# A change to a kernel

A Trainium2 kernel in raw Bass. Each change is traced through the code before it is run; then its result is given, and at the end why.

## The inputs

From the reference program:

~~~python
kernel_name = 'mk_gnn_resnorm_d4_gnn_r8_53d14e'
~~~

The reference program's inputs, by name, type and shape:

~~~text
x: float32 [12500, 64]
src: int32 [200000]
dst: int32 [200000]
edge_attr_32: float32 [200000, 32]
edge_type_32: int32 [200000]
L0_gnn_W1_l: float32 [64, 64]
L0_gnn_b1: float32 [64]
L0_gnn_W1_r: float32 [64, 64]
L0_gnn_W2_l: float32 [64, 64]
L0_gnn_b2: float32 [64]
L0_gnn_W2_r: float32 [64, 64]
L2_gnn_relation_emb: float32 [32, 64]
L2_gnn_W: float32 [128, 64]
L3_gnn_W1: float32 [96, 64]
L3_gnn_b1: float32 [64]
L3_gnn_W2: float32 [64, 64]
L3_gnn_b2: float32 [64]
~~~

## The kernel

This version passes the check below. Parts that the changes do not touch are left out, as marked.

~~~python
from contextlib import ExitStack
import concourse.bass as bass
from concourse import mybir
ALU = mybir.AluOpType
ACT = mybir.ActivationFunctionType
AX = mybir.AxisListType.X
F32 = mybir.dt.float32
I32 = mybir.dt.int32
P = 128
NODES = 12500
EDGES = 200000
D = 64
EA = 32
REL = 32
NB = 100
ROWS = P * NB
PAD_NODE = 98 * P
G = 7
J = 1568
JG = J // G
T = (P * J + 99 * (P - 1)) // P
TG = T // G
BIG = 1.0e30
# ... lines 24 to 26 left out
class Chain:
    def __init__(self, eng, sem):
        self.eng, self.sem, self.n, self.loop = eng, sem, 0, 0
    def inc(self, ins):
        ins.then_inc(self.sem, 1)
        self.n += 1
    def wait(self):
        self.eng.wait_ge(self.sem, self.loop + self.n)
    def link(self, ins):
        self.inc(ins)
        self.wait()
    def enter(self, i, steps):
        self.loop, self.steps, self.at = i * steps, steps, self.n
    def leave(self, trips):
        assert self.n - self.at == self.steps, (self.n - self.at, self.steps)
        self.loop = 0
        self.n = self.at + self.steps * trips
def build(nc, A, out, debug=None):
    with ExitStack() as ctx:
        def sb(name, shape, dt=F32):
            return ctx.enter_context(nc.sbuf_tensor(name, shape, dt))
        def sem(name):
            return ctx.enter_context(nc.semaphore(name))
        def dram(name, shape, dt=F32):
            return nc.dram_tensor(name, shape, dt, kind="Internal").ap()
        NA = NB * D
        nodes = [sb(f"nodes{i}", [P, NB * (D + 1) if i == 3 else NA]) for i in range(5)]
        far = {o: sb(f"far_{o}", [P, T], I32) for o in "ds"}
        loc = {o: sb(f"loc_{o}", [P, T]) for o in "ds"}
        rel = sb("rel", [P, T])
        tblk_sb = sb("tblk", [33, TG * 8], I32)
        tblk = {"d": tblk_sb[0:1, :], "s": tblk_sb[32:33, :]}
        ident = sb("ident", [P, P])
        before = sb("before", [P, P])
        ones = sb("ones", [P, P])
        iota_n = sb("iota_n", [P, P])
        small = sb("small", [P, 8])
        cnt = sb("cnt", [P, NB])
        base = sb("base", [P, NB])
# ... lines 66 to 73 stand in the diff
        table = [dram(f"table{i}", [ROWS, 96 if i >= 2 else D]) for i in range(4)]
        s_const = sem("s_const")
        s_dma = sem("s_dma")
        dma_n = [0]
        s_v = sem("s_v")
        vn = [0]
        s_nop = sem("s_nop")
        s_scat = [sem(f"s_scat{h}") for h in range(2)]
        s_st = [sem(f"s_st{h}") for h in range(2)]
        s_ea = [sem(f"s_ea{h}") for h in range(2)]
        s_rd = [sem(f"s_rd{h}") for h in range(2)]
        s_cp = [sem(f"s_cp{h}") for h in range(2)]
        s_ac = [sem(f"s_ac{h}") for h in range(2)]
        s_pe = sem("s_pe")
        pen = [0]
        n_sort = {"ac": 0, "scat": 0, "st": 0, "rd": 0, "ea": 0}
        def pool_wait(pool, s, v):
            pool.wait_ge(s, v)
            pool.sem_inc(s_nop, 1)
        with nc.Block() as block:
            @block.gpsimd
            def _(pool):
                nc.gpsimd.iota(iota_n[:], pattern=[[1, P]], base=0, channel_multiplier=0,
                               allow_small_or_imprecise_dtypes=True).then_inc(s_const, 1)
                nc.gpsimd.memset(ident[:], 0.0).then_inc(s_const, 1)
                nc.gpsimd.memset(before[:], 0.0).then_inc(s_const, 1)
                nc.gpsimd.memset(ones[:], 1.0).then_inc(s_const, 1)
# ... lines 101 to 108 left out
        def sort(o):
            W = 2 + EA if o == "d" else 3
# ... lines 111 to 115 left out
            blkF, mask, scan, pos = view(1, 0), view(1, 1), view(1, 2), view(1, 3)
# ... lines 117 to 125 left out
            stage = [M[h][:, 0:G * W].rearrange("p (g w) -> p g w", w=W) if W <= 13 else
# ... lines 127 to 133 left out
            with nc.Block() as block:
                NFILL = TG // 6 + 1
                @block.sync
                def _(sp):
                    sp.dma_start(nearI, near_in).then_inc(s_dma, 16)
                    sp.dma_start(farI, far_in).then_inc(s_dma, 16)
                    if o == "s":
                        sp.dma_start(relI, A["typ"]).then_inc(s_dma, 16)
# ... lines 142 to 151 left out
                def _(pool):
                    pool.wait_ge(s_v, v0 + 1)
                    nc.gpsimd.iota(iota_t, pattern=[[1, T]], base=0, channel_multiplier=0,
                                   allow_small_or_imprecise_dtypes=True).then_inc(s_pe, 1)
                @block.vector
                def _(dve):
                    c = Chain(dve, s_v)
                    c.n = vn[0]
                    fr = fillI.rearrange("p (t w) -> p t w", w=W)
# ... lines 161 to 281 left out
                def _(pool):
                    with pool.Fori(0, TR, 1) as i:
                        for h in range(2):
                            pool_wait(pool, s_st[h], st0 + i + 1)
                            for k in range(G):
                                pool.indirect_dma_start(rec[:, :], bass.IndirectOffsetOnAxis(nidx[h][:, k:k + 1], 0),
                                                        stage[h][:, k, :], None).then_inc(s_scat[h], 16)
                    for h in range(2):
                        pool.wait_ge(s_scat[h], sc0 + 16 * G * TR)
# ... lines 291 to 295 left out
            CT = 49
# ... lines 297 to 300 left out
                def _(sp):
                    with sp.Fori(0, T // CT // 2, 1) as i:
                        for h in range(2):
                            sp.wait_ge(s_cp[h], cp0[0] + i * (PW) + 1)
                            sp.dma_start(buf[h], rv[:, bass.ds((2 * i + h) * (CT * W), CT * W)]).then_inc(s_rd[h], 16)
# ... lines 306 to 322 left out
        acc = nodes[3][:, 0:NB * (D + 1)].rearrange("p (b w) -> p b w", w=D + 1)
        X, H, Y, Z = (nodes[i][:, 0:NA].rearrange("p (b w) -> p b w", w=D) for i in (0, 1, 2, 4))
# ... lines 325 to 327 left out
        bias = {n: sb(f"b_{n}", [P, D]) for n in ("b0a", "b0b", "b3a")}
# ... lines 329 to 334 left out
        def node_linear(inA, scale, inB, w, bias_ap, relu, dst):
            K = P if inB is not None else D
            base_n = lin_n[0]
            R = NB // 4
            with nc.Block() as block:
                @block.vector
                def _(dve):
# ... lines 342 to 356 left out
                    def finish(i):
# ... lines 358 to 360 left out
                        if bias_ap is not None:
                            ins = nc.vector.tensor_tensor(dst[:, b4, :], src, bias_ap.unsqueeze(1).to_broadcast([P, 4, D]), ALU.add)
                        else:
                            ins = nc.vector.tensor_copy(dst[:, b4, :], src)
# ... lines 365 to 373 left out
                def _(pe):
                    def blocks(i, first):
# ... lines 376 to 378 left out
                        for k in range(4):
                            last = nc.tensor.transpose(ps[0][:, k * P:(k + 1) * P], ct[:, k, :], ident[:])
# ... lines 381 to 384 left out
                        for k in range(4):
                            last = nc.tensor.matmul(ps[2][:, k * D:(k + 1) * D], ctT[0:K, k * P:(k + 1) * P], w,
# ... lines 387 to 392 left out
                def _(act):
                    def copy(i, first):
                        act.wait_ge(s_lt, base_n + i + 1)
                        if not first:
                            act.wait_ge(s_lm, base_n + i)
                        nc.scalar.copy(ctT[0:K, :], ps[0][0:K, :]).then_inc(s_la, 1)
                    copy(0, True)
                    with act.Fori(1, R, 1) as i:
                        copy(i, False)
            lin_n[0] += R
        def vector_steps(f):
            with nc.Block() as block:
                @block.vector
                def _(dve):
                    c = Chain(dve, s_v)
                    c.n = vn[0]
                    f(c)
                    vn[0] = c.n
        def bc(v):
            return v[:, :].unsqueeze(2).to_broadcast([P, NB, D])
        s_sq = sem("s_sq")
        sq_n = [0]
        def root(v, r):
            with nc.Block() as block:
                @block.scalar
                def _(act):
                    nc.scalar.activation(r[:], v[:], ACT.Sqrt).then_inc(s_sq, 1)
                @block.vector
                def _(dve):
                    dve.wait_ge(s_sq, sq_n[0] + 1)
                    c = Chain(dve, s_v)
                    c.n = vn[0]
                    c.link(nc.vector.tensor_scalar(r[:], r[:], 1e-30, None, ALU.max))
                    c.link(nc.vector.reciprocal(nv[2][:], r[:]))
                    c.link(nc.vector.tensor_tensor(nv[2][:], v[:], nv[2][:], ALU.mult))
                    c.link(nc.vector.tensor_tensor(r[:], r[:], nv[2][:], ALU.add))
                    c.link(nc.vector.tensor_scalar(r[:], r[:], 0.5, None, ALU.mult))
                    vn[0] = c.n
            sq_n[0] += 1
        def layernorm(a, b, dst):
# ... lines 433 to 439 left out
            def scale(c):
                c.link(nc.vector.reciprocal(nv[1][:], nv[1][:]))
                c.link(nc.vector.tensor_tensor(dst, a, bc(nv[1]), ALU.mult))
            vector_steps(moments)
            root(nv[0], nv[1])
            vector_steps(scale)
        def l2norm(a, b, dst):
            def squares(c):
                c.link(nc.vector.tensor_tensor(b, a, a, ALU.mult))
                c.link(nc.vector.tensor_reduce(nv[0][:], b, AX, ALU.add))
            def scale(c):
                c.link(nc.vector.tensor_scalar(nv[1][:], nv[1][:], EPS_L2, None, ALU.max))
                c.link(nc.vector.reciprocal(nv[1][:], nv[1][:]))
                c.link(nc.vector.tensor_tensor(dst, a, bc(nv[1]), ALU.mult))
            vector_steps(squares)
            root(nv[0], nv[1])
            vector_steps(scale)
        def store_table(tab, parts):
            with nc.Block() as block:
                @block.sync
                def _(sp):
                    tv = tab.rearrange("(p b) w -> p b w", p=P)
                    for src, lo, hi in parts:
                        sp.dma_start(tv[:, :, lo:hi], src).then_inc(s_dma, 16)
# ... lines 464 to 470 stand in the diff
        iota_b = iota_n[:, :].unsqueeze(1).to_broadcast([P, G, P])
        def tile_blocks(engine, o, g):
            return nc.values_load_multi_w_load_instructions(
                tblk[o][:, bass.ds(g * 8, G)], engines=[engine], min_val=0, max_val=NB - 1,
                skip_runtime_bounds_check_because="a tile's block is a count of buckets minus one")[1]
        def stage_indices(act, o, i, h, first):
            g = 2 * i + h
            if not first:
                act.wait_ge(s_grp, n_g[0] + 2 * i + h - 1)
            nc.scalar.copy(nidx[h][:], far[o][:, bass.ds(g * G, G)]).then_inc(s_ix[h], 1)
        def gather_rows(pool, s_ga, tab, i, h, stride, w):
            pool_wait(pool, s_ix[h], n_ix[0] + i + 1)
            for k in range(G):
                pool.indirect_dma_start(M[h][:, k * stride:k * stride + w], None, tab[:, :],
                                        bass.IndirectOffsetOnAxis(nidx[h][:, k:k + 1], 0)).then_inc(s_ga[h], 16)
        def onehot(dve, o, i, h, first):
            g = 2 * i + h
            if not first:
                dve.wait_ge(s_grp, n_g[0] + 2 * i + h - 1)
            near = loc[o][:, bass.ds(g * G, G)].unsqueeze(2).to_broadcast([P, G, P])
            nc.vector.tensor_tensor(S[h][:].rearrange("p (g n) -> p g n", g=G), iota_b, near,
                                    ALU.is_equal).then_inc(s_oh, 1)
        def add_tiles(dve, o, i, h, bank):
            g = 2 * i + h
            blk = tile_blocks(mybir.EngineType.DVE, o, g)
            dve.wait_ge(s_grp, n_g[0] + g + 1)
            for k in range(G):
                a = acc[:, bass.ds(blk[k], 1), :]
                nc.vector.tensor_tensor(a, a, bank[:, k * 65:(k + 1) * 65].unsqueeze(1), ALU.add).then_inc(s_add, 1)
                dve.wait_ge(s_add, (n_acc[0] + g) * G + k + 1)
            dve.sem_inc(s_acc, 1)
        def seg_pass(o, tab):
            s_ga = ga[n_pass[0]]
            with nc.Block() as block:
                @block.scalar
                def _(act):
                    for h in range(2):
                        stage_indices(act, o, 0, h, True)
                    with act.Fori(1, R, 1) as i:
                        for h in range(2):
                            stage_indices(act, o, i, h, False)
                @block.gpsimd
                def _(pool):
                    with pool.Fori(0, R, 1) as i:
                        for h in range(2):
                            gather_rows(pool, s_ga, tab, i, h, 65, D)
                    for h in range(2):
                        pool.wait_ge(s_ga[h], 16 * G * R)
                @block.vector
                def _(dve):
                    onehot(dve, o, 0, 0, True)
                    onehot(dve, o, 0, 1, True)
                    add_tiles(dve, o, 0, 0, ps[0])
                    with dve.Fori(1, R, 1) as i:
                        onehot(dve, o, i, 0, False)
                        add_tiles(dve, o, i - 1, 1, ps[1])
                        onehot(dve, o, i, 1, False)
                        add_tiles(dve, o, i, 0, ps[0])
                    add_tiles(dve, o, R - 1, 1, ps[1])
                @block.tensor
                def _(pe):
                    def group(i, h, first):
                        g = 2 * i + h
                        pe.wait_ge(s_oh, n_g[0] + g + 1)
                        if not first:
                            pe.wait_ge(s_acc, n_acc[0] + g - 1)
                        pe.wait_ge(s_ga[h], 16 * G * (i + 1))
                        for k in range(G):
                            last = nc.tensor.matmul(ps[h][:, k * 65:(k + 1) * 65], S[h][:, k * P:(k + 1) * P],
                                                    M[h][:, k * 65:(k + 1) * 65], start=True, stop=True)
                        last.then_inc(s_grp, 1)
# ... lines 542 to 557 left out
        with nc.Block() as block:
            @block.sync
            def _(sp):
                sp.dma_start(X, A["x"].rearrange("(b p) w -> p b w", p=P)).then_inc(s_dma, 16)
                for n in wts:
                    sp.dma_start(wts[n][:], A[n]).then_inc(s_dma, 16)
                for n in bias:
                    sp.dma_start(bias[n][:], A[n].partition_broadcast(P)).then_inc(s_dma, 16)
                sp.wait_ge(s_dma, dma_n[0] + 16 * (1 + len(wts) + len(bias)))
# ... lines 567 to 583 left out
        vector_steps(lambda c: c.link(nc.vector.tensor_tensor(Y, Y, X, ALU.add)))
        layernorm(Y, H, X)
        if debug != "l0":
            def l1_start(c):
                c.inc(nc.vector.tensor_copy(Y, X))
                c.inc(nc.vector.tensor_copy(H, X))
                c.link(nc.vector.tensor_tensor(Z, X, bc(dinv), ALU.mult))
                clear_acc(c)
            vector_steps(l1_start)
            for layer in range(3):
                store_table(table[layer % 2], [(Z, 0, D)])
                seg_pass("s", table[layer % 2])
                def l1_step(c):
                    c.link(nc.vector.tensor_tensor(acc[:, :, 0:D], acc[:, :, 0:D], bc(dinv), ALU.mult))
                    c.link(nc.vector.tensor_tensor(H, acc[:, :, 0:D], H, ALU.add))
                def l1_next(c):
                    c.inc(nc.vector.tensor_tensor(Y, Y, H, ALU.add))
                    c.link(nc.vector.tensor_tensor(Z, H, bc(dinv), ALU.mult))
                    clear_acc(c)
                vector_steps(l1_step)
                l2norm(H, Z, H)
                vector_steps(l1_next)
            def l1_end(c):
# ... lines 607 to 770 stand in the diff
        with nc.Block() as block:
            @block.tensor
            def _(pe):
                nc.tensor.matmul(ps[0][0:D, 0:REL], wts["WT"][:, 0:D], wts["relT"][:], start=True, stop=True)
                nc.tensor.matmul(ps[0][0:D, REL:2 * REL], wts["WT"][:, D:2 * D], wts["relT"][:], start=True,
                                 stop=True).then_inc(s_pe, 1)
            @block.vector
            def _(dve):
                dve.wait_ge(s_pe, pen[0] + 1)
                nc.vector.tensor_copy(pq_w[:], ps[0][0:D, 0:2 * REL]).then_inc(s_v, 1)
                dve.wait_ge(s_v, vn[0] + 1)
        pen[0] += 1
        vn[0] += 1
# ... lines 784 to 800 stand in the diff
                c.link(nc.vector.tensor_tensor(Z, acc[:, :, 0:D], bc(nv[0]), ALU.mult))
                c.link(nc.vector.tensor_tensor(Y, Y, Z, ALU.add))
            vector_steps(hop_sum)
# ... lines 804 to 809 stand in the diff
        eb = [M[0][:, h * EW:(h + 1) * EW] for h in range(2)]
        eT, hT, uc = V[0], ST[1][0:D + 1, :], M[1][:, 0:G * D]
        q3 = {n: sem("s_m_" + n) for n in ("eb", "eb1", "st", "stc", "uc", "h", "hc", "m", "mc")}
        s_eb = [q3["eb"], q3["eb1"]]
        def edge_mlp_pass(U):
            q = q3
            rv = rec_d.rearrange("(p t) w -> p (t w)", p=P)
            WR = 2 + EA
            with nc.Block() as block:
                @block.sync
                def _(sp):
                    def load(i, h, first):
                        g = 2 * i + h
                        if not first:
                            sp.wait_ge(q["st"], g - 1)
                        sp.dma_start(eb[h], rv[:, bass.ds(g * (G * WR), G * WR)]).then_inc(s_eb[h], 16)
                    for h in range(2):
                        load(0, h, True)
                    with sp.Fori(1, R, 1) as i:
                        for h in range(2):
                            load(i, h, False)
                @block.vector
                def _(dve):
                    onehot(dve, "d", 0, 0, True)
                    onehot(dve, "d", 0, 1, True)
                    add_tiles(dve, "d", 0, 0, ps[7])
                    with dve.Fori(1, R, 1) as i:
                        onehot(dve, "d", i, 0, False)
                        add_tiles(dve, "d", i - 1, 1, ps[7])
                        onehot(dve, "d", i, 1, False)
                        add_tiles(dve, "d", i, 0, ps[7])
                    add_tiles(dve, "d", R - 1, 1, ps[7])
                @block.scalar
                def _(act):
                    def group(i, h, first):
                        g = 2 * i + h
                        blk = tile_blocks(mybir.EngineType.Activation, "d", g)
                        if not first:
                            act.wait_ge(q["h"], g)
                        for k in range(G):
                            nc.scalar.copy(uc[:, k * D:(k + 1) * D].unsqueeze(1),
                                           U[:, bass.ds(blk[k], 1), :]).then_inc(q["uc"], 1)
                        act.wait_ge(q["st"], g + 1)
                        nc.scalar.copy(ST[0][:, 0:512], ps[0][:, 0:512]).then_inc(q["stc"], 1)
                        nc.scalar.copy(ST[0][:, 512:G * P], ps[1][:, 0:G * P - 512]).then_inc(q["stc"], 1)
                        nc.scalar.copy(eT[0:EA, 0:512], ps[2][0:EA, 0:512]).then_inc(q["stc"], 1)
                        nc.scalar.copy(eT[0:EA, 512:G * P], ps[3][0:EA, 0:G * P - 512]).then_inc(q["stc"], 1)
# ... lines 857 to 862 left out
                        if not first:
                            act.wait_ge(s_grp, n_g[0] + g)
# ... lines 865 to 873 left out
                def _(pe):
                    def group(i, h, first):
# ... lines 876 to 883 left out
                        for k in range(G):
                            last = nc.tensor.transpose(ps[2 + k // 4][0:EA, (k % 4) * P:(k % 4 + 1) * P],
# ... lines 886 to 891 left out
                        for k in range(G):
# ... lines 893 to 895 left out
                            last = nc.tensor.matmul(o_ap, wts["w3b"][:], eT[0:EA, k * P:(k + 1) * P],
# ... lines 897 to 901 left out
                        for k in range(G):
                            last = nc.tensor.matmul(ps[6][:, k * D:(k + 1) * D], hT[:, k * P:(k + 1) * P],
# ... lines 904 to 908 left out
                        for k in range(G):
                            last = nc.tensor.matmul(ps[7][:, k * 65:(k + 1) * 65], S[h][:, k * P:(k + 1) * P],
# ... lines 911 to 932 left out
            def _(sp):
                sp.dma_start(out[0:97 * P, :].rearrange("(b p) w -> p b w", p=P), X[:, 0:97, :]).then_inc(s_dma, 16)
                sp.dma_start(out[97 * P:NODES, :], X[0:NODES - 97 * P, 97, :]).then_inc(s_dma, 16)
                sp.wait_ge(s_dma, dma_n[0] + 32)
# ... lines 937 to 970 left out
~~~

## The check

Each version is built for the chip and then run in the instruction-level simulator with its race detector on. The run must end, and the outputs must be finite and agree with the reference within bounds. A version can fail by a data race, a semaphore race, a deadlock, NaN or inf, wrong values, a read of memory that it has not written, or a refusal by the build. The simulator fills memory that was never written with NaN and refuses most reads of bytes that still belong to an earlier tile.

## Change 1, to the kernel above

~~~diff
--- before.py
+++ after.py
@@ -66,8 +66,12 @@
         S = [sb(f"S{h}", [P, G * P]) for h in range(2)]
         ST = [sb(f"ST{h}", [P, G * P]) for h in range(2)]
         M = [sb(f"M{h}", [P, G * 96]) for h in range(2)]
+        spare = [nodes[0][:, k * (G * P):(k + 1) * (G * P)] for k in range(7)]
+        S4 = [S[0][:], S[1][:], spare[0], spare[1]]
+        ST4 = [ST[0][:], ST[1][:], spare[2], spare[3]]
+        M4 = [M[0][:], M[1][:], spare[4][:, 0:G * 96], spare[5][:, 0:G * 96]]
         M2 = [sb(f"M2{h}", [P, G * 65]) for h in range(2)]
-        nidx = [sb(f"nidx{h}", [P, G], I32) for h in range(2)]
+        nidx = [sb(f"nidx{h}", [P, G], I32) for h in range(4)]
         ps = [ctx.enter_context(nc.psum_tensor(f"ps{i}", [P, 512], F32)) for i in range(8)]
         rec_d = dram("rec_d", [P * T, 2 + EA])
         rec_s = dram("rec_s", [P * T, 3])
@@ -464,7 +468,7 @@
                     sp.wait_ge(s_dma, dma_n[0] + 16 * len(parts))
             dma_n[0] += 16 * len(parts)
         s_ix = [sem(f"s_ix{h}") for h in range(2)]
-        ga = [[sem(f"s_ga{n}_{h}") for h in range(2)] for n in range(7)]
+        ga = [[sem(f"s_ga{n}_{h}") for h in range(2)] for n in range(5)]
         s_oh, s_grp, s_acc, s_add = sem("s_oh"), sem("s_grp"), sem("s_acc"), sem("s_add")
         n_ix, n_pass, n_g, n_acc = [0], [0], [0], [0]
         R = TG // 2
@@ -607,164 +611,228 @@
                 c.link(nc.vector.scalar_tensor_tensor(out=Y, in0=Y, scalar=0.25, in1=X, op0=ALU.mult, op1=ALU.add))
             vector_steps(l1_end)
             layernorm(Y, H, X)
-        V = [sb(f"V{h}", [P, G * P]) for h in range(1)] * 2
+        V = [sb("V0", [P, G * P])[:], spare[6]]
         ty = sb("ty", [P, G * REL])
-        sc = sb("sc", [P, G])
-        ex = sb("ex", [P, G])
+        sc = [sb(f"sc{h}", [P, G]) for h in range(2)]
         mt = sb("mt", [P, G])
-        mn = sb("mn", [P, G])
-        fac = sb("fac", [P, 2 * G])
-        mx = sb("mx", [P, NB])
-        s_at = {n: sem("s_at_" + n) for n in ("st", "stc", "pe", "neg", "v", "vt", "mt", "me", "arg", "ex", "w", "agg",
-                                              "d", "f", "own", "done")}
-        n_at = [0]
-        OWN = 11 + 5 * G
-        def attention_pass(tab, PQ):
-            s_ga = ga[n_pass[0]]
+        run = [sb(f"run{h}", [P, G + 1]) for h in range(2)]
+        fac = [sb(f"fac{h}", [P, G]) for h in range(2)]
+        fresh = far["d"][:].bitcast(F32)
+        s_at = {n: sem("s_at_" + n) for n in ("st", "stc", "p", "mask", "v", "vt", "max", "me", "arg", "ex", "w", "agg",
+                                              "fac", "own", "acc")}
+        n_at = [0, 0]
+        SL = 4
+        ga4 = [[sem(f"s_gb{n}_{h}") for h in range(SL)] for n in range(2)]
+        s_ix4 = [sem(f"s_iy{h}") for h in range(SL)]
+        def need(eng, s, v):
+            if not isinstance(v, int) or v > 0:
+                eng.wait_ge(s, v)
+        def schedule(eng, step, extra, enter=None, leave=None):
+            for t in range(2):
+                step(t, t % SL, t // SL)
+            LOOPS = (TG - 2) // SL - 1
+            with eng.Fori(0, LOOPS, 1) as i:
+                if enter:
+                    enter(i)
+                for u in range(SL):
+                    step(i * SL + (2 + u), (2 + u) % SL, i + (2 + u) // SL)
+            if leave:
+                leave(LOOPS)
+            for t in range(2 + SL * LOOPS, TG + extra):
+                step(t, t % SL, t // SL)
+        def there(t, lo=0, hi=TG):
+            return not isinstance(t, int) or lo <= t < hi
+        def attention_pass(hop, tab, Pn):
+            s_ga = ga4[hop]
             q = s_at
-            b0 = n_at[0]
+            b0, own0 = n_at
+            ix0 = [hop * len(range(u, TG, SL)) for u in range(SL)]
             with nc.Block() as block:
                 @block.gpsimd
                 def _(pool):
-                    with pool.Fori(0, R, 1) as i:
-                        for h in range(2):
-                            gather_rows(pool, s_ga, tab, i, h, 96, 96)
-                    for h in range(2):
-                        pool.wait_ge(s_ga[h], 16 * G * R)
+                    def step(t, u, turn):
+                        pool_wait(pool, s_ix4[u], ix0[u] + turn + 1)
+                        for k in range(G):
+                            pool.indirect_dma_start(M4[u][:, k * 96:(k + 1) * 96], None, tab[:, :],
+                                                    bass.IndirectOffsetOnAxis(nidx[u][:, k:k + 1], 0)
+                                                    ).then_inc(s_ga[u], 16)
+                    schedule(pool, step, 0)
+                    for u in range(SL):
+                        pool.wait_ge(s_ga[u], 16 * G * len(range(u, TG, SL)))
                 @block.scalar
                 def _(act):
-                    def group(i, h, first):
-                        g = 2 * i + h
-                        act.wait_ge(s_oh, n_g[0] + g + 1)
-                        if not (first and h == 0):
-                            act.wait_ge(q["vt"], b0 + g)
-                        nc.scalar.activation(V[h][:], S[h][:], ACT.Copy, bias=-BIG, scale=BIG).then_inc(q["neg"], 1)
-                        act.wait_ge(q["st"], b0 + g + 1)
-                        nc.scalar.copy(ST[h][:, 0:512], ps[0][:, 0:512]).then_inc(q["stc"], 1)
-                        nc.scalar.copy(ST[h][:, 512:G * P], ps[1][:, 0:G * P - 512]).then_inc(q["stc"], 1)
-                        act.wait_ge(q["arg"], b0 + g + 1)
-                        nc.scalar.activation(ex[:], sc[:], ACT.Exp).then_inc(q["ex"], 1)
-                        act.wait_ge(q["d"], b0 + g + 1)
-                        nc.scalar.activation(fac[:], fac[:], ACT.Exp).then_inc(q["f"], 1)
-                    for h in range(2):
-                        stage_indices(act, "s", 0, h, True)
-                    for h in range(2):
-                        group(0, h, True)
-                    with act.Fori(1, R, 1) as i:
-                        for h in range(2):
-                            stage_indices(act, "s", i, h, False)
-                            group(i, h, False)
+                    def stage(g, u):
+                        need(act, q["w"], b0 + g - SL + 1 if not isinstance(g, int) or g >= SL else 0)
+                        nc.scalar.copy(nidx[u][:], far["s"][:, bass.ds(g * G, G)]).then_inc(s_ix4[u], 1)
+                    def step(t, u, turn):
+                        v = (u + 3) % SL
+                        w = (u + 1) % SL
+                        if there(t + 1):
+                            act.wait_ge(q["st"], b0 + t + 2)
+                            nc.scalar.copy(ST4[w][:, 0:512], ps[0][:, 0:512]).then_inc(q["stc"], 1)
+                            nc.scalar.copy(ST4[w][:, 512:G * P], ps[1][:, 0:G * P - 512]).then_inc(q["stc"], 1)
+                            act.wait_ge(s_oh, n_g[0] + t + 2)
+                            if there(t - 1):
+                                act.wait_ge(q["vt"], b0 + t)
+                            nc.scalar.activation(V[w % 2], S4[w], ACT.Copy, bias=-BIG,
+                                                 scale=BIG).then_inc(q["mask"], 1)
+                        if there(t - 1):
+                            act.wait_ge(q["max"], b0 + t)
+                            nc.scalar.activation(fac[v % 2][:], fac[v % 2][:], ACT.Exp).then_inc(q["fac"], 1)
+                            act.wait_ge(q["arg"], b0 + t)
+                            if there(t - 3):
+                                act.wait_ge(s_grp, n_g[0] + t - 2)
+                            Wv = M2[v % 2][:, 0:G * 65].rearrange("p (g w) -> p g w", w=65)
+                            nc.scalar.activation(Wv[:, :, D], sc[v % 2][:], ACT.Exp).then_inc(q["ex"], 1)
+                            act.wait_ge(q["ex"], b0 + t)
+                            for k in range(G):
+                                ins = nc.scalar.activation(Wv[:, k, 0:D], M4[v][:, k * 96:k * 96 + D], ACT.Copy,
+                                                           scale=Wv[:, k, D:D + 1])
+                            ins.then_inc(q["w"], 1)
+                            if there(t + 3):
+                                stage(t + 3, v)
+                    def stage_first(act):
+                        act.wait_ge(q["st"], b0 + 1)
+                        nc.scalar.copy(ST4[0][:, 0:512], ps[0][:, 0:512]).then_inc(q["stc"], 1)
+                        nc.scalar.copy(ST4[0][:, 512:G * P], ps[1][:, 0:G * P - 512]).then_inc(q["stc"], 1)
+                        act.wait_ge(s_oh, n_g[0] + 1)
+                        nc.scalar.activation(V[0], S4[0], ACT.Copy, bias=-BIG, scale=BIG).then_inc(q["mask"], 1)
+                    for g in range(3):
+                        stage(g, g)
+                    stage_first(act)
+                    schedule(act, step, 1)
                 @block.tensor
                 def _(pe):
-                    def group(i, h, first):
-                        g = 2 * i + h
-                        blk = tile_blocks(mybir.EngineType.PE, "s", g)
+                    def turn_onehots(g, u):
                         pe.wait_ge(s_oh, n_g[0] + g + 1)
-                        if not (first and h == 0):
-                            pe.wait_ge(q["stc"], 2 * (b0 + g))
+                        need(pe, q["stc"], 2 * (b0 + g))
                         for k in range(G):
                             last = nc.tensor.transpose(ps[k // 4][:, (k % 4) * P:(k % 4 + 1) * P],
-                                                       S[h][:, k * P:(k + 1) * P], ident[:])
+                                                       S4[u][:, k * P:(k + 1) * P], ident[:])
                         last.then_inc(q["st"], 1)
+                    def near_part(g, u):
+                        blk = tile_blocks(mybir.EngineType.PE, "s", g)
                         pe.wait_ge(q["stc"], 2 * (b0 + g + 1))
-                        if not (first and h == 0):
-                            pe.wait_ge(q["arg"], b0 + g)
+                        if there(g - 2):
+                            pe.wait_ge(q["v"], b0 + g - 1)
                         for k in range(G):
-                            last = nc.tensor.matmul(ps[4][:, k * REL:(k + 1) * REL], ST[h][:, k * P:(k + 1) * P],
-                                                    PQ[:, bass.ds(blk[k], 1), 0:REL], start=True, stop=True)
-                        last.then_inc(q["pe"], 1)
-                        pe.wait_ge(q["v"], b0 + g + 1)
-                        for k in range(G):
-                            last = nc.tensor.transpose(ps[2 + k // 4][:, (k % 4) * P:(k % 4 + 1) * P],
-                                                       V[h][:, k * P:(k + 1) * P], ident[:])
-                        last.then_inc(q["vt"], 1)
-                        pe.wait_ge(q["mt"], b0 + g + 1)
-                        for k in range(G):
-                            last = nc.tensor.matmul(ps[4][:, 256 + k:257 + k], ST[h][:, k * P:(k + 1) * P],
-                                                    mt[:, k:k + 1], start=True, stop=True)
-                        last.then_inc(q["me"], 1)
-                        pe.wait_ge(q["w"], b0 + g + 1)
-                        for k in range(G):
-                            last = nc.tensor.matmul(ps[5][:, k * 65:(k + 1) * 65], S[h][:, k * P:(k + 1) * P],
-                                                    M2[h][:, k * 65:(k + 1) * 65], start=True, stop=True)
-                        last.then_inc(s_grp, 1)
-                    for h in range(2):
-                        group(0, h, True)
-                    with pe.Fori(1, R, 1) as i:
-                        for h in range(2):
-                            group(i, h, False)
+                            c0 = (u % 2) * (G * REL) + k * REL
+                            last = nc.tensor.matmul(ps[4][:, c0:c0 + REL], ST4[u][:, k * P:(k + 1) * P],
+                                                    Pn[:, bass.ds(blk[k], 1), 0:REL], start=True, stop=True)
+                        last.then_inc(q["p"], 1)
+                    def step(t, u, turn):
+                        v, w = (u + 3) % SL, (u + 1) % SL
+                        if there(t + 1):
+                            turn_onehots(t + 1, w)
+                        if there(t - 1):
+                            pe.wait_ge(q["max"], b0 + t)
+                            for k in range(G):
+                                c0 = (v % 2) * 8 + k
+                                last = nc.tensor.matmul(ps[5][:, c0:c0 + 1], ST4[v][:, k * P:(k + 1) * P],
+                                                        run[v % 2][:, k + 1:k + 2], start=True, stop=True)
+                            last.then_inc(q["me"], 1)
+                        if there(t + 1):
+                            near_part(t + 1, w)
+                        if there(t):
+                            pe.wait_ge(q["v"], b0 + t + 1)
+                            for k in range(G):
+                                last = nc.tensor.transpose(ps[2 + k // 4][:, (k % 4) * P:(k % 4 + 1) * P],
+                                                           V[u % 2][:, k * P:(k + 1) * P], ident[:])
+                            last.then_inc(q["vt"], 1)
+                        if there(t - 1):
+                            pe.wait_ge(q["w"], b0 + t)
+                            if there(t - 3):
+                                pe.wait_ge(q["acc"], b0 + t - 2)
+                            for k in range(G):
+                                last = nc.tensor.matmul(ps[6 + v % 2][:, k * 65:(k + 1) * 65],
+                                                        S4[v][:, k * P:(k + 1) * P],
+                                                        M2[v % 2][:, k * 65:(k + 1) * 65], start=True, stop=True)
+                            last.then_inc(s_grp, 1)
+                    turn_onehots(0, 0)
+                    near_part(0, 0)
+                    schedule(pe, step, 1)
                 @block.vector
                 def _(dve):
                     c = Chain(dve, q["own"])
-                    own0 = b0 * OWN
-                    def group(i, h, first):
-                        g = 2 * i + h
-                        c.loop, c.n = own0 + g * OWN, 0
-                        blk = tile_blocks(mybir.EngineType.DVE, "s", g)
-                        Mv = M[h][:, 0:G * 96].rearrange("p (g w) -> p g w", w=96)
+                    c.n = own0
+                    def onehot4(g, u):
+                        if there(g - SL):
+                            dve.wait_ge(s_grp, n_g[0] + g - SL + 1)
+                            dve.wait_ge(q["mask"], b0 + g - SL + 1)
+                        near = loc["s"][:, bass.ds(g * G, G)].unsqueeze(2).to_broadcast([P, G, P])
+                        nc.vector.tensor_tensor(S4[u].rearrange("p (g n) -> p g n", g=G), iota_b, near,
+                                                ALU.is_equal).then_inc(s_oh, 1)
+                    def scores(g, u, turn):
+                        Mv = M4[u].rearrange("p (g w) -> p g w", w=96)
                         tv = ty[:].rearrange("p (g r) -> p g r", r=REL)
-                        Wv = M2[h][:, 0:G * 65].rearrange("p (g w) -> p g w", w=65)
+                        uv = V2[:].rearrange("p (g r) -> p g r", r=REL)
                         one = [P, G, REL]
-                        col = bass.ds(g * G, G)
-                        c.link(nc.vector.tensor_tensor(tv, iota_n[:, 0:REL].unsqueeze(1).to_broadcast(one),
-                                                       rel[:, col].unsqueeze(2).to_broadcast(one), ALU.is_equal))
-                        dve.wait_ge(s_ga[h], 16 * G * (i + 1))
-                        dve.wait_ge(q["pe"], b0 + g + 1)
-                        u = V2[:, 0:G * REL].rearrange("p (g r) -> p g r", r=REL)
-                        c.link(nc.vector.tensor_tensor(u, Mv[:, :, D:D + REL],
-                                                       ps[4][:, 0:G * REL].rearrange("p (g r) -> p g r", r=REL), ALU.add))
-                        c.link(nc.vector.tensor_tensor(u, u, tv, ALU.mult))
-                        c.link(nc.vector.tensor_reduce(sc[:], u, AX, ALU.add))
-                        c.link(nc.vector.scalar_tensor_tensor(out=sc[:], in0=sc[:], scalar=0.2, in1=sc[:],
+                        c.inc(nc.vector.tensor_tensor(tv, iota_n[:, 0:REL].unsqueeze(1).to_broadcast(one),
+                                                      rel[:, bass.ds(g * G, G)].unsqueeze(2).to_broadcast(one),
+                                                      ALU.is_equal))
+                        dve.wait_ge(s_ga[u], 16 * G * (turn + 1))
+                        dve.wait_ge(q["p"], b0 + g + 1)
+                        c0 = (u % 2) * (G * REL)
+                        c.link(nc.vector.tensor_tensor(uv, Mv[:, :, D:D + REL],
+                                                       ps[4][:, c0:c0 + G * REL].rearrange("p (g r) -> p g r", r=REL),
+                                                       ALU.add))
+                        c.link(nc.vector.tensor_tensor(uv, uv, tv, ALU.mult))
+                        s1 = sc[u % 2]
+                        if there(g - 2):
+                            dve.wait_ge(q["ex"], b0 + g - 1)
+                        c.link(nc.vector.tensor_reduce(s1[:], uv, AX, ALU.add))
+                        c.link(nc.vector.scalar_tensor_tensor(out=s1[:], in0=s1[:], scalar=0.2, in1=s1[:],
                                                               op0=ALU.mult, op1=ALU.max))
-                        dve.wait_ge(q["neg"], b0 + g + 1)
-                        Vv = V[h][:].rearrange("p (g n) -> p g n", n=P)
-                        nc.vector.tensor_tensor(Vv, Vv, sc[:].unsqueeze(2).to_broadcast([P, G, P]),
+                        dve.wait_ge(q["mask"], b0 + g + 1)
+                        Vv = V[u % 2].rearrange("p (g n) -> p g n", n=P)
+                        nc.vector.tensor_tensor(Vv, Vv, s1[:].unsqueeze(2).to_broadcast([P, G, P]),
                                                 ALU.add).then_inc(q["v"], 1)
+                    def maxima(g, u):
+                        new, old = run[u % 2], run[1 - u % 2]
                         dve.wait_ge(q["vt"], b0 + g + 1)
+                        c.inc(nc.vector.tensor_copy(new[:, 0:1], old[:, G:G + 1]))
                         c.inc(nc.vector.tensor_reduce(mt[:, 0:4], ps[2][:, 0:512].rearrange("p (g n) -> p g n", n=P),
                                                       AX, ALU.max))
                         c.link(nc.vector.tensor_reduce(mt[:, 4:G], ps[3][:, 0:3 * P].rearrange("p (g n) -> p g n", n=P),
                                                        AX, ALU.max))
-                        dve.sem_inc(q["mt"], 1)
+                        fr = fresh[:, bass.ds(g * G, G)]
+                        c.link(nc.vector.tensor_tensor_scan(new[:, 1:G + 1], fr, mt[:], new[:, 0:1], ALU.add, ALU.max))
+                        if there(g - 2):
+                            dve.wait_ge(q["acc"], b0 + g - 1)
+                        c.link(nc.vector.tensor_tensor(fac[u % 2][:], new[:, 0:G], fr, ALU.add))
+                        nc.vector.tensor_tensor(fac[u % 2][:], fac[u % 2][:], new[:, 1:G + 1],
+                                                ALU.subtract).then_inc(q["max"], 1)
+                    def exponents(g, u):
+                        s1 = sc[u % 2]
                         dve.wait_ge(q["me"], b0 + g + 1)
-                        c.link(nc.vector.tensor_tensor(sc[:], sc[:], ps[4][:, 256:256 + G], ALU.subtract))
-                        nc.vector.tensor_scalar(sc[:], sc[:], 0.0, None, ALU.min).then_inc(q["arg"], 1)
-                        for k in range(G):
-                            m = mx[:, bass.ds(blk[k], 1)]
-                            c.inc(nc.vector.tensor_scalar(fac[:, k:k + 1], m, 0.0, None, ALU.add))
-                            c.link(nc.vector.tensor_tensor(mn[:, k:k + 1], m, mt[:, k:k + 1], ALU.max))
-                            c.link(nc.vector.tensor_scalar(m, mn[:, k:k + 1], 0.0, None, ALU.add))
-                        c.link(nc.vector.tensor_tensor(fac[:, 0:G], fac[:, 0:G], mn[:], ALU.subtract))
-                        c.link(nc.vector.tensor_tensor(fac[:, G:2 * G], mt[:], mn[:], ALU.subtract))
-                        dve.sem_inc(q["d"], 1)
-                        dve.wait_ge(q["ex"], b0 + g + 1)
-                        c.inc(nc.vector.tensor_copy(Wv[:, :, D], ex[:]))
-                        nc.vector.tensor_tensor(Wv[:, :, 0:D], Mv[:, :, 0:D],
-                                                ex[:].unsqueeze(2).to_broadcast([P, G, D]), ALU.mult).then_inc(q["w"], 1)
-                        c.wait()
-                        dve.wait_ge(q["w"], b0 + g + 1)
-                        dve.sem_inc(q["done"], 1)
-                        dve.wait_ge(q["f"], b0 + g + 1)
+                        c.link(nc.vector.tensor_tensor(s1[:], s1[:], ps[5][:, (u % 2) * 8:(u % 2) * 8 + G],
+                                                       ALU.subtract))
+                        nc.vector.tensor_scalar(s1[:], s1[:], 0.0, None, ALU.min).then_inc(q["arg"], 1)
+                    def accumulate(g, u):
+                        blk = tile_blocks(mybir.EngineType.DVE, "s", g)
+                        dve.wait_ge(q["fac"], b0 + g + 1)
                         dve.wait_ge(s_grp, n_g[0] + g + 1)
                         for k in range(G):
                             a = acc[:, bass.ds(blk[k], 1), :]
-                            w = ps[5][:, k * 65:(k + 1) * 65].unsqueeze(1)
-                            c.link(nc.vector.tensor_scalar(a, a, fac[:, k:k + 1], None, ALU.mult))
-                            c.link(nc.vector.scalar_tensor_tensor(out=a, in0=w, scalar=fac[:, G + k:G + k + 1], in1=a,
-                                                                  op0=ALU.mult, op1=ALU.add))
-                        assert c.n == OWN, c.n
-                    onehot(dve, "s", 0, 0, True)
-                    onehot(dve, "s", 0, 1, True)
-                    group(0, 0, True)
-                    with dve.Fori(1, R, 1) as i:
-                        onehot(dve, "s", i, 0, False)
-                        group(i - 1, 1, False)
-                        onehot(dve, "s", i, 1, False)
-                        group(i, 0, False)
-                    group(R - 1, 1, False)
-            n_ix[0] += R
-            n_pass[0] += 1
+                            c.link(nc.vector.scalar_tensor_tensor(
+                                out=a, in0=a, scalar=fac[u % 2][:, k:k + 1],
+                                in1=ps[6 + u % 2][:, k * 65:(k + 1) * 65].unsqueeze(1), op0=ALU.mult, op1=ALU.add))
+                        dve.sem_inc(q["acc"], 1)
+                    def step(t, u, turn):
+                        if there(t + 1):
+                            onehot4(t + 1, (u + 1) % SL)
+                        if there(t - 1):
+                            maxima(t - 1, (u + 3) % SL)
+                        if there(t):
+                            scores(t, u, turn)
+                        if there(t - 1):
+                            exponents(t - 1, (u + 3) % SL)
+                        if there(t - 2):
+                            accumulate(t - 2, (u + 2) % SL)
+                    steps = SL * (1 + 4 + 3 + 2 + 1 + G)
+                    onehot4(0, 0)
+                    schedule(dve, step, 2, lambda i: c.enter(i, steps), lambda n: c.leave(n))
+                    n_at[1] = c.n
             n_g[0] += TG
             n_at[0] += TG
         V2 = sb("V2", [P, G * REL])
@@ -784,17 +852,36 @@
         def l2_start(c):
             c.inc(nc.vector.tensor_copy(Y, X))
             c.inc(nc.vector.tensor_copy(H, X))
-            c.wait()
+            row = nodes[4][0:1, 0:T]
+            c.link(nc.vector.tensor_copy(row.rearrange("p (g w) -> p g w", w=G),
+                                         tblk["s"].rearrange("p (g w) -> p g w", w=8)[:, :, 0:G]))
+            c.link(nc.vector.tensor_tensor(nodes[4][0:1, T + 1:2 * T], row[:, 1:T], row[:, 0:T - 1], ALU.not_equal))
+            c.link(nc.vector.memset(nodes[4][0:1, T:T + 1], 1.0))
         vector_steps(l2_start)
+        with nc.Block() as block:
+            CH = 476
+            @block.tensor
+            def _(pe):
+                for n, k in enumerate(range(0, T, CH)):
+                    w = min(CH, T - k)
+                    nc.tensor.matmul(ps[n][:, 0:w], ones[0:1, :], nodes[4][0:1, T + k:T + k + w], start=True,
+                                     stop=True).then_inc(s_pe, 1)
+            @block.vector
+            def _(dve):
+                for n, k in enumerate(range(0, T, CH)):
+                    w = min(CH, T - k)
+                    dve.wait_ge(s_pe, pen[0] + n + 1)
+                    nc.vector.tensor_scalar(fresh[:, k:k + w], ps[n][:, 0:w], -BIG, None, ALU.mult)
+        pen[0] += 4
         for hop in range(2):
             node_linear(Y, None, None, pq_w[:], None, False, Z)
             t2 = table[2 + hop]
             store_table(t2, [(Y, 0, D), (Z[:, :, REL:2 * REL], D, D + REL)])
             def hop_start(c):
                 clear_acc(c)
-                c.link(nc.vector.memset(mx[:], -BIG))
+                c.link(nc.vector.memset(run[1][:], -BIG))
             vector_steps(hop_start)
-            attention_pass(t2, Z)
+            attention_pass(hop, t2, Z)
             def hop_sum(c):
                 c.link(nc.vector.tensor_scalar(nv[0][:, :], acc[:, :, D], 1e-30, None, ALU.max))
                 c.link(nc.vector.reciprocal(nv[0][:], nv[0][:]))
@@ -804,6 +891,12 @@
             l2norm(Y, Z, Y)
             vector_steps(lambda c: c.link(nc.vector.scalar_tensor_tensor(out=H, in0=H, scalar=0.5, in1=Y, op0=ALU.mult,
                                                                          op1=ALU.add)))
+        with nc.Block() as block:
+            @block.sync
+            def _(sp):
+                sp.dma_start(X, table[2].rearrange("(p b) w -> p b w", p=P)[:, :, 0:D]).then_inc(s_dma, 16)
+                sp.wait_ge(s_dma, dma_n[0] + 16)
+        dma_n[0] += 16
         vector_steps(lambda c: c.link(nc.vector.tensor_tensor(Y, X, H, ALU.add)))
         layernorm(Y, H, X)
         EW = G * (2 + EA)
~~~

### Trace

1. Hunks in order.
 - Hunk 1: `spare` cuts seven 896-column pieces from `nodes[0]` (X). `S4`, `ST4`, `M4` get four slots each, and `nidx` grows to four.
 - Hunk 2: `ga` goes from 7 to 5 pairs.
 - Hunk 3: `V` becomes two APs. `sc`, `run`, `fac` are paired; `fresh` is `far["d"]` read as fp32. `ga4`, `s_ix4`, `schedule` and a pipelined `attention_pass` arrive, using ps[0] to ps[7] and the `s_at` semaphores.
 - Hunk 4: `l2_start` builds block-change flags in `nodes[4]`. A PE/DVE block broadcasts them into `fresh` through ps[0] to ps[3]. `hop_start` clears `run[1]` and the call takes `hop`.
 - Hunk 5: X is reloaded from `table[2]`.

2. Sizes. T = (200704 + 12573)//128 = 1666, TG = 238, G = 7, SL = 4. `spare` needs 7·896 = 6272 columns of the 6400 in `nodes[0]`. New SBUF is about 148 bytes per partition, against removed `mx` (400 bytes), `ex` and `mn`, so no space sum is needed. S4, ST4 and V pieces are 896 wide; M4 uses 672 of 896. All fit.

3. Is X still needed while the spares overwrite it? `l2_start` copies X into Y and H. Hop 0 stores `(Y, 0, D)` into `table[2]` before Y changes; hop 1 writes `table[3]`. The reload takes columns 0:D of `table[2]` and waits for 16 before X is read. X comes back intact.

4. Flags. `row` is 1666 columns and the flags sit at 1666..3331 of 6400. The `not_equal` operands both have 1665 elements. Copy, compare and memset are all linked. Chunks of 476 give widths 476, 476, 476, 238, each within one bank, with four increments matching `pen[0] += 4`. Matmul operands both start at partition 0 with K = 1. The `fresh` writes carry no increment; the next DVE reader of them is `maxima`, after `hop_start` issues linked memsets on the same in-order DVE queue, whose completions are waited on. That closes the local order. Whether a later hidden line still needs `far["d"]` as indices cannot be told; the printed edge pass reads `loc["d"]`, `tblk["d"]` and `rec_d` only.

5. `schedule` by hand. Steps t = 0 and 1 run straight. LOOPS = 236//4 − 1 = 58. The loop covers t = 4i + 2 + u, that is 2..5 at i = 0 and 230..233 at i = 57. The tail is 234..237 plus `extra`. Slots: t = 2, 3, 4, 5 use 2, 3, 0, 1 with turns 0, 0, 1, 1. Symbolic `there` returns true; at t = 2 the conditions on t − 3 only wait for counts already reached (`n_g[0]+0`, `b0+0`). The DVE chain per iteration of four steps is 4·(1+4+3+2+1+7) = 72. In code: scores link/inc 1+4 (tv, add, mult, reduce, leaky) = 5; maxima 2 incs, then links for reduce, scan and add = 5; exponents 1; accumulate 7. Total 18 per step, and the constant's bracket is 18 as well. The assertion holds.

6. Who stages the indices of each tile on ACT? Before the schedule: `for g in range(3): stage(g, g)`, so tiles 0, 1, 2 in slots 0, 1, 2. In `step`, `if there(t + 3): stage(t + 3, v)` is nested under `if there(t - 1):`.
 - t = 0: `there(-1)` is false, so nothing is staged.
 - t = 1: v = 0, `stage(4, 0)`.
 - t = 2: v = 1, `stage(5, 1)`.
 - t = 3: v = 2, `stage(6, 2)`.
 - t = 4: v = 3, `stage(7, 3)`.
 Tile 3 is never staged. Is `s_ix4[3]` raised elsewhere? Its only increment is in `stage`, so its first one comes at ACT t = 4.

7. Pool side. t = 0, 1, 2 wait for 1 on slots 0, 1, 2 and are met. At t = 3, u = 3, turn = 0: `pool_wait(pool, s_ix4[u], ix0[u] + turn + 1)` needs `s_ix4[3]` ≥ 1. It must wait for ACT to reach the end of its step 4.

8. Can ACT reach `stage(7, 3)` without gather 3? At t = 4, ACT first does `act.wait_ge(q["max"], b0 + t)`, that is 4. The fourth `max` comes from DVE `maxima(3, ...)`, which waits for `vt` ≥ 4. PE raises the fourth `vt` in its step 3 after `pe.wait_ge(q["v"], b0 + t + 1)`, so `v` ≥ 4. The fourth `v` is at the end of DVE `scores(3, 3, 0)`, behind `dve.wait_ge(s_ga[u], 16 * G * (turn + 1))`, so `s_ga[3]` ≥ 112. Those 112 come only from Pool's seven gathers at t = 3. The circle is Pool → ACT → DVE → PE → DVE → Pool, with no outside increment.

9. Do tiles 0 to 2 get that far? In step 0 PE turns one-hots 1 after `stc` ≥ 2, raised by `stage_first`. Then near part 1 follows `stc` ≥ 4 from ACT step 0. V of tile 0 waits for `v` 1, which DVE reaches after gather 0. In step 1 DVE gives `max` 1 after `vt` 1, PE gives `me` 1, and DVE gives `arg` 1 after scores(1). ACT gives `fac`, `ex`, `w` for tile 0. Steps 2 and 3 repeat this with gathers 1 and 2 present, so the machine reaches the cycle.

10. Remaining places. ps[4] is shared by parity. `near_part(t+1)` waits only for `v` ≥ b0 + t, so PE may write one half while `scores(t)` reads the other half of the same bank. The Trainium skill's PSUM page makes a bank × quadrant simultaneous access an error, whatever the columns. In step 0 DVE's read waits for seven indirect gathers, while PE waits for four ACT copies, so an overlap depends on timing. ps[5] is safer: `me` of tile t follows `max` of t, issued after the linked read in `exponents(t-1)`. ps[6] and ps[7] are held by `acc`. ps[2] and ps[3] are rewritten for tile t only after `v` of t, which DVE issues after the linked reductions of t − 1.

11. Operand legality. The `accumulate` instruction has one tensor from PSUM (`in1`), and `exponents` likewise has one. Gathers and memory accesses on Pool touch no PSUM. No build refusal is visible.

12. Weighing. The missing staging of tile 3 stops hop 0 at that tile on every schedule. The ps[4] overlap is only possible, and depends on timing. The forecast is a hang, with Pool held on `s_ix4[3]` ≥ 1 and ACT held on `max` ≥ 4.

Verdict before the run: it deadlocks (chance of passing: 3 in 100).

### Result

The version failed with a data race.

~~~text
PsumBankConflict: PSUM bank conflict (core 0): PE WRITE(ps4) and the earlier DVE READ(ps4) both use PSUM bank 4, partitions 0-31, and nothing orders them: the earlier instruction is DVE instruction #11669 and engine PE is only synchronized with DVE instructions through #11667.
Prior Instruction I-6517 : DVE TensorTensor wait:S[s_at_p]>=1 out=[dt.float32@V2_set:[[224, 128], [1, 224]]] in=[dt.float32@M0_set+64:[[672, 128], [96, 7], [1, 32]], dt.float32@ps4_set:[[512, 128], [1, 224]]] op=AluOpType.add  update:S[s_at_own]++1
Current Instruction I-5545 :  PE Matmult out=[dt.float32@ps4_set+224:[[512, 128], [1, 32]]] in=[dt.float32@nodes4_set:R[PE_tmp_5543][[6400, 128], [1, 32]], dt.float32@ST1_set:[[896, 128], [1, 128]]] start_tensor_calc=True stop_tensor_calc=True tile_size=(128, 128) tile_position=(0, 0) 
~~~

## Why change 1 failed

Another version passed the same check. Against the failing version:

~~~diff
--- before.py
+++ after.py
@@ -697,7 +697,7 @@
                         nc.scalar.copy(ST4[0][:, 512:G * P], ps[1][:, 0:G * P - 512]).then_inc(q["stc"], 1)
                         act.wait_ge(s_oh, n_g[0] + 1)
                         nc.scalar.activation(V[0], S4[0], ACT.Copy, bias=-BIG, scale=BIG).then_inc(q["mask"], 1)
-                    for g in range(3):
+                    for g in range(SL):
                         stage(g, g)
                     stage_first(act)
                     schedule(act, step, 1)
@@ -716,8 +716,7 @@
                         if there(g - 2):
                             pe.wait_ge(q["v"], b0 + g - 1)
                         for k in range(G):
-                            c0 = (u % 2) * (G * REL) + k * REL
-                            last = nc.tensor.matmul(ps[4][:, c0:c0 + REL], ST4[u][:, k * P:(k + 1) * P],
+                            last = nc.tensor.matmul(ps[4 + u % 2][:, k * REL:(k + 1) * REL], ST4[u][:, k * P:(k + 1) * P],
                                                     Pn[:, bass.ds(blk[k], 1), 0:REL], start=True, stop=True)
                         last.then_inc(q["p"], 1)
                     def step(t, u, turn):
@@ -727,8 +726,7 @@
                         if there(t - 1):
                             pe.wait_ge(q["max"], b0 + t)
                             for k in range(G):
-                                c0 = (v % 2) * 8 + k
-                                last = nc.tensor.matmul(ps[5][:, c0:c0 + 1], ST4[v][:, k * P:(k + 1) * P],
+                                last = nc.tensor.matmul(ps[4 + v % 2][:, 256 + k:257 + k], ST4[v][:, k * P:(k + 1) * P],
                                                         run[v % 2][:, k + 1:k + 2], start=True, stop=True)
                             last.then_inc(q["me"], 1)
                         if there(t + 1):
@@ -772,9 +770,8 @@
                                                       ALU.is_equal))
                         dve.wait_ge(s_ga[u], 16 * G * (turn + 1))
                         dve.wait_ge(q["p"], b0 + g + 1)
-                        c0 = (u % 2) * (G * REL)
                         c.link(nc.vector.tensor_tensor(uv, Mv[:, :, D:D + REL],
-                                                       ps[4][:, c0:c0 + G * REL].rearrange("p (g r) -> p g r", r=REL),
+                                                       ps[4 + u % 2][:, 0:G * REL].rearrange("p (g r) -> p g r", r=REL),
                                                        ALU.add))
                         c.link(nc.vector.tensor_tensor(uv, uv, tv, ALU.mult))
                         s1 = sc[u % 2]
@@ -805,7 +802,9 @@
                     def exponents(g, u):
                         s1 = sc[u % 2]
                         dve.wait_ge(q["me"], b0 + g + 1)
-                        c.link(nc.vector.tensor_tensor(s1[:], s1[:], ps[5][:, (u % 2) * 8:(u % 2) * 8 + G],
+                        if there(g + 2):
+                            dve.wait_ge(q["p"], b0 + g + 3)
+                        c.link(nc.vector.tensor_tensor(s1[:], s1[:], ps[4 + u % 2][:, 256:256 + G],
                                                        ALU.subtract))
                         nc.vector.tensor_scalar(s1[:], s1[:], 0.0, None, ALU.min).then_inc(q["arg"], 1)
                     def accumulate(g, u):
~~~

`near_part(1, 1)` writes ps[4] from column 224. Its only waits are `pe.wait_ge(q["stc"], 2 * (b0 + g + 1))`, that is 4 in hop 0. `there(g - 2)` is false, so there is no `v` wait. `scores(0, 0, 0)` reads `ps[4][:, 0:224]` after `p` ≥ 1. The message's `M0_set`, `ps4_set+224` and `ST1_set` fit this pair. Instruction #11667 is likely the one-hot of tile 1, the last DVE work that PE's waits cover. The read is #11669. Later tiles have the same gap, since `v` ≥ b0 + g - 1 covers only `scores(g - 2)`.

The columns are disjoint, but the Trainium skill's PSUM page guards by bank × quadrant, and the message applies that rule to unordered pairs.

The repair gives each parity its own bank with `ps[4 + u % 2]`, so the `v` wait now covers the last score read of that bank. Column 256 puts `me` in the same bank. The added `dve.wait_ge(q["p"], b0 + g + 3)` therefore puts `near_part(g + 2)` before the read in `exponents(g)`. Later `v` and `max` waits order the next writes after it. This is a cure.

A chip can be harmed: overlapping accesses raise `PSUM_COLLISION` and spoil read data. Whether they overlap on a given chip run is not run.

The trace in hindsight. Step 10 found the pair, but closed it with "an overlap depends on timing", and step 12 ranked it below the hang. The assumption was that the accesses must coincide to be reported. The check asks only whether anything orders them, and tile 1 has no `v` wait at all. Tiles 0 and 1 also come before tile 3, so the code gave the order of the two faults.

The missing staging of tile 3 is a real second fault, not run. `for g in range(SL):` removes it in the passing version. Step 8 placed ACT wrongly. In DVE step 3, `scores(3, ...)` stands before `exponents(2, ...)`, so `arg` never reaches 3, and ACT stops in its own step 3 at `act.wait_ge(q["arg"], b0 + t)`. It never reaches the wait for `max` ≥ 4. Even in step 4 its first wait would be on `q["st"]`, not `q["max"]`. Step 9's claim that step 3 repeats step 2 and step 12's held wait fall with it.

To carry over. When a pipelined pass splits one PSUM bank by columns between alternate tiles, check that each PE write is ordered against every DVE read of that bank, the first tiles without a guard wait included. Rank an unordered pair by where it stands in the program, not by how likely the overlap seems.
